# A change to a kernel

A Trainium2 kernel in Tile for eight cores. Each change is traced through the code before it is run; then its result is given, and at the end why.

## The inputs

From the reference program:

~~~python
kernel_name = 'mk_conv_seq_d1_conv_nhwc512_91566b'
~~~

The reference program's inputs, by name, type and shape, before any split over the cores:

~~~text
x: bfloat16 [8, 30, 30, 512]
L0_conv_w_q: bfloat16 [512, 512]
L0_conv_b_q: bfloat16 [512]
L0_conv_w_k: bfloat16 [512, 512]
L0_conv_b_k: bfloat16 [512]
L0_conv_w_v: bfloat16 [512, 512]
L0_conv_b_v: bfloat16 [512]
L0_conv_w_o: bfloat16 [512, 512]
L0_conv_b_o: bfloat16 [512]
L0_conv_dist_bias: bfloat16 [60, 8]
L0_conv_dir_bias: bfloat16 [16, 8]
L0_conv_ln1_g: bfloat16 [512]
L0_conv_ln1_b: bfloat16 [512]
L0_conv_w1: bfloat16 [512, 2048]
L0_conv_b1: bfloat16 [2048]
L0_conv_w2: bfloat16 [2048, 512]
L0_conv_b2: bfloat16 [512]
L0_conv_ln2_g: bfloat16 [512]
L0_conv_ln2_b: bfloat16 [512]
~~~

## The kernel

This version passes the check below.

~~~python
import numpy as np
import ml_dtypes
import concourse.bass as bass
import concourse.tile as tile
from concourse import mybir
from concourse.replica_groups import get_cc_xor_peer_info
BF = mybir.dt.bfloat16
F32 = mybir.dt.float32
AF = mybir.ActivationFunctionType
ALU = mybir.AluOpType
AX = mybir.AxisListType
G = 30
S = G * G
D = 512
NH = 8
DK = 64
FF = 2048
EPS = 1e-5
KT = 120
NKT = 8
SP = KT * NKT
BL = 450
OFF = (0, 128, 256, 322)
PITCH = 60
TR = 62
TN = TR * PITCH
ML = 43 * PITCH
QT = 90
MLQ = 30 * PITCH
BIAS_MAX = 8.0
INV_MIN, INV_MAX = 4e-31, 1.1e26
MW = 2592
GOOD = 2 * 128 * 64 + 2 * 76 * NH
def input_shard_spec():
    return {"x": (("core_a", "core_b", "hbm"), None, None, None)}
def _one_hot_bias_table(sign):
    a = np.arange(TR)[:, None]
    b = np.arange(PITCH)[None, :]
    dh = sign * (a - 29) + 0 * b
    dw = sign * (b - 29) + 0 * a
    dist = np.sqrt(dh.astype(np.float64) ** 2 + dw.astype(np.float64) ** 2)
    di = np.minimum(dist.astype(np.int64), 59)
    ang = np.arctan2(dh.astype(np.float64), dw.astype(np.float64)) + np.pi
    ri = (ang / (2.0 * np.pi) * 16.0).astype(np.int64) % 16
    ri = np.where((dh == 0) & (dw == 0), 0, ri)
    ok = (np.abs(dh) < G) & (np.abs(dw) < G)
    oh = np.zeros((76, TR, PITCH), np.float32)
    for i in range(TR):
        for j in range(PITCH):
            if ok[i, j]:
                oh[di[i, j], i, j] = 1.0
                oh[60 + ri[i, j], i, j] = 1.0
    return oh.reshape(76, TN).astype(ml_dtypes.bfloat16)
def kernel(tc, ins, outs):
    nc = tc.nc
    with (
        tc.sbuf_pool(name="const", bufs=1) as cp,
        tc.sbuf_pool(name="big", bufs=1) as bp,
        tc.sbuf_pool(name="lap", bufs=1) as lp,
        tc.sbuf_pool(name="lap2", bufs=1) as l2,
        tc.sbuf_pool(name="work", bufs=2) as wp,
        tc.sbuf_pool(name="small", bufs=4) as sp,
        tc.psum_pool(name="psS", bufs=3) as psS,
        tc.psum_pool(name="psM", bufs=1) as psM,
        tc.manual_schedule(engines={mybir.EngineType.PE, mybir.EngineType.SP}),
    ):
        _body(tc, nc, ins, outs, cp, bp, lp, l2, wp, sp, psS, psM)
def _body(tc, nc, ins, outs, cp, bp, lp, l2, wp, sp, psS, psM):
    x = ins["x"].rearrange("b h w d -> (b h w) d")
    out = outs[0].rearrange("b h w d -> b (h w) d")
    W = {k[len("L0_conv_"):]: v for k, v in ins.items() if k != "x"}
    onehot_d = nc.inline_tensor(_one_hot_bias_table(1), "bias_onehot")
    onehot_q_d = nc.inline_tensor(_one_hot_bias_table(-1), "bias_onehot_by_query")
    ident_d = nc.inline_tensor(np.eye(128, dtype=np.float32).astype(ml_dtypes.bfloat16), "ident128")
    tab_d = nc.dram_tensor("bias_exp_table", [NH, TN], BF)
    tabq_d = nc.dram_tensor("bias_table_by_query", [NH, TN], F32)
    ctx_d = nc.dram_tensor("ctx_rows", [S, D], BF)
    ident = cp.tile([128, 128], BF, name="ident")
    nc.scalar.dma_start(ident[:], ident_d[:])
    xs = lp.tile([KT, NKT, D], BF, name="xs", offset=0)
    for t in (0, 2, 4):
        nc.sync.dma_start(xs[:, t:t + 2, :], x[t * KT:(t + 2) * KT, :].rearrange("(t p) d -> p t d", p=KT))
    warm = cp.tile([128, 512], BF, name="warm")
    nc.vector.memset(warm[:], 0.0)
    def weight(pool, name, n, **kw):
        w = pool.tile([128, W[name].shape[0] // 128, n], BF, name="t_" + name, **kw)
        return w, W[name][:, :].rearrange("(k p) n -> p k n", p=128)
    wq, wq_d = weight(lp, "w_q", D, offset=24576)
    wk, wk_d = weight(lp, "w_k", D, offset=28672)
    wv, wv_d = weight(lp, "w_v", D, offset=32768)
    wo, wo_d = weight(bp, "w_o", D)
    w1, w1_d = weight(bp, "w1", FF)
    oh = lp.tile([76, TN], BF, name="oh", offset=8192)
    nc.scalar.dma_start(wq[:, :, 0:128], wq_d[:, :, 0:128])
    nc.gpsimd.dma_start(wk[:, :, 0:128], wk_d[:, :, 0:128])
    nc.sync.dma_start(oh[:], onehot_d[:])
    nc.sync.dma_start(xs[:, 6, :], x[6 * KT:7 * KT, :])
    nc.sync.dma_start(xs[0:60, 7, :], x[7 * KT:S, :])
    nc.sync.dma_start(wv[:], wv_d)
    tabs = cp.tile([76, NH], BF, name="tabs")
    def colvec(v):
        return v[:].rearrange("(n p) -> p n", p=128)
    casts = []
    def vec128(name, n, eng):
        raw = cp.tile([128, n], BF, name=name + "_r")
        eng.dma_start(raw[:], colvec(W[name]))
        v = cp.tile([128, n], F32, name=name + "_c")
        casts.append(lambda: nc.gpsimd.tensor_copy(v[:], raw[:]))
        return v
    def row128(name, eng):
        v = cp.tile([128, D], BF, name=name + "_b")
        h = W[name][:]
        eng.dma_start(v[:], bass.AP(h.tensor, h.offset, [[0, 128], [1, D]]))
        return v
    bqk = cp.tile([128, 2, 4], BF, name="bqk")
    nc.gpsimd.dma_start(bqk[:, 0, :], colvec(W["b_q"]))
    nc.gpsimd.dma_start(bqk[:, 1, :], colvec(W["b_k"]))
    nc.scalar.dma_start(tabs[0:60, :], W["dist_bias"][:, :])
    nc.scalar.dma_start(tabs[60:76, :], W["dir_bias"][:, :])
    bv = row128("b_v", nc.sync)
    nc.sync.dma_start(wq[:, :, 128:D], wq_d[:, :, 128:D])
    nc.sync.dma_start(wk[:, :, 128:D], wk_d[:, :, 128:D])
    bqs = cp.tile([128, 4], F32, name="bqs")
    bk = cp.tile([128, 4], F32, name="bk")
    KK = l2.tile([128, 4, SP], BF, name="KK", offset=0)
    Q = l2.tile([128, 4, S], BF, name="Q", offset=7680)
    VA = l2.tile([KT, NKT, NH, DK + 1], BF, name="VA", offset=14880)
    nc.vector.memset(KK[:, :, S:SP], 0.0)
    nc.gpsimd.memset(VA[:, 7, :, :], 0.0)
    nc.gpsimd.memset(VA[:, 0:7, :, DK:DK + 1], 1.0)
    nc.gpsimd.memset(VA[0:60, 7, :, DK:DK + 1], 1.0)
    eps = cp.tile([128, 1], F32, name="eps")
    nc.gpsimd.memset(eps[:], EPS)
    powm = cp.tile([128, 1], F32, name="powm")
    nc.gpsimd.memset(powm[:], -0.5)
    ones = cp.tile([KT, KT], F32, name="ones")
    nc.vector.memset(ones[:], -1.0 / KT)
    xT = lp.tile([128, 4, S], BF, name="xT", offset=36864)
    def keep_warm(n):
        ps = psS.tile([128, 2, 512], F32, name="ps_w", tag="s")
        for _ in range(n):
            nc.tensor.matmul(ps[:, 0, :], warm[:, 0:128], warm[:], start=True, stop=True)
    start = tc.manual_schedule(engines={mybir.EngineType.Activation, mybir.EngineType.DVE, mybir.EngineType.Pool})
    start.__enter__()
    keep_warm(5)
    gl = sp.tile([1, 1], F32, name="gl")
    nc.scalar.activation(gl[:], warm[0:1, 0:1], AF.Exp)
    def x_transposed(t):
        n = KT if t < 7 else 60
        if t % 4 < 2 or t > 3:
            ps = psM.tile([128, 4, 128], BF, name="ps_t", tag="mm" if t % 2 == 0 else "c")
        else:
            ps = psS.tile([128, 4, 128], BF, name="ps_t2", tag="s")
        for k in range(4):
            nc.tensor.transpose(ps[:, k, 0:n], xs[0:n, t, k * 128:(k + 1) * 128], ident[0:n, 0:n])
        dst, src = xT[:, :, t * KT:t * KT + n], ps[:, :, 0:n]
        nc.vector.tensor_copy(dst, src)
    nshift = cp.tile([KT, 4], F32, name="nshift")
    turn = {"both": True, "n": 0}
    def fill_tag():
        turn["n"] += turn["both"]
        return "c" if turn["both"] and turn["n"] % 2 == 0 else "mm"
    def proj_q(p, b):
        c = slice(b * BL, (b + 1) * BL)
        ps = psM.tile([128, 512], F32, name="ps_q", tag=fill_tag())
        for k in range(4):
            nc.tensor.matmul(ps[:, 0:BL], wq[:, k, p * 128:(p + 1) * 128], xT[:, k, c], start=(k == 0), stop=(k == 3))
        with tc.high_priority():
            nc.vector.tensor_scalar(Q[:, p, c], ps[:, 0:BL], 0.125, bqs[:, p:p + 1], ALU.mult, ALU.add)
    def proj_k(p, b):
        c = slice(b * BL, (b + 1) * BL)
        if p == 0 and b == 0:
            ps = psS.tile([128, 512], F32, name="ps_k0", tag="s")
        else:
            ps = psM.tile([128, 512], F32, name="ps_k", tag=fill_tag())
        for k in range(4):
            nc.tensor.matmul(ps[:, 0:BL], wk[:, k, p * 128:(p + 1) * 128], xT[:, k, c], start=(k == 0), stop=(k == 3))
        with tc.high_priority():
            nc.vector.tensor_scalar_add(KK[:, p, c], ps[:, 0:BL], bk[:, p:p + 1])
    top = {}
    def shift_max(p):
        top[p] = sp.tile([KT, 1], F32, name="cs", tag="cs")
        ps = psS.tile([128, 2, 512], F32, name="ps_e", tag="s")
        for e in range(2):
            r = slice(64 * e, 64 * e + 64)
            nc.tensor.matmul(ps[0:KT, e, 0:128], KK[r, p, KT:2 * KT], Q[r, p, 0:128], start=True, stop=True)
        with tc.high_priority():
            nc.vector.tensor_reduce(top[p][:], ps[0:KT, :, 0:128], AX.XY, ALU.max)
    def shift_mean(p):
        if p == 0:
            ps = psS.tile([128, 512], F32, name="ps_c0", tag="s")
        else:
            ps = psM.tile([128, 512], F32, name="ps_c", tag=fill_tag() if turn["both"] else "c")
        nc.tensor.matmul(ps[0:KT, 0:1], ones[:], top[p][:], start=True, stop=True)
        with tc.high_priority():
            nc.vector.tensor_copy(nshift[:, p:p + 1], ps[0:KT, 0:1])
    def v_tiles(t, p, m=2):
        c = slice(p * 128, (p + 1) * 128)
        ps = psM.tile([128, 4, 128], F32, name="ps_v", tag=fill_tag())
        for s in range(m):
            n = KT if t + s < 7 else 60
            for k in range(4):
                nc.tensor.matmul(ps[0:n, s, :], xT[:, k, (t + s) * KT:(t + s) * KT + n], wv[:, k, c],
                                 start=(k == 0), stop=(k == 3))
        b = bv[:, c]
        for n, w in ((KT, slice(0, m)),) if t + m < 8 else ((KT, slice(0, m - 1)), (60, slice(m - 1, m))):
            nt = w.stop - w.start
            nc.vector.tensor_tensor(VA[0:n, t + w.start:t + w.stop, 2 * p:2 * p + 2, 0:DK],
                                    ps[0:n, w, :].rearrange("p t (h d) -> p t h d", h=2),
                                    bass.AP(b.tensor, b.offset, [[b.ap[0][0], n], [0, nt], [DK, 2], [1, DK]]), ALU.add)
    te = lp.tile([NH, TN], BF, name="te", offset=16384)
    def bias_table(c):
        ps = psS.tile([128, 2, 512], F32, name="ps_b", tag="s")
        for s in range(2):
            o = (2 * c + s) * 465
            nc.tensor.matmul(ps[0:NH, s, 0:465], tabs[:], oh[:, o:o + 465], start=True, stop=True)
        nc.scalar.activation(te[:, 2 * c * 465:(2 * c + 2) * 465].rearrange("h (s n) -> h s n", s=2),
                             ps[0:NH, :, 0:465], AF.Exp)
    for t in range(4):
        x_transposed(t)
    nc.vector.tensor_scalar_mul(bqs[:], bqk[:, 0, :], 0.125)
    nc.vector.tensor_copy(bk[:], bqk[:, 1, :])
    proj_q(0, 0)
    proj_k(0, 0)
    x_transposed(4)
    x_transposed(5)
    shift_max(0)
    bias_table(0)
    bias_table(1)
    x_transposed(6)
    shift_mean(0)
    x_transposed(7)
    bias_table(2)
    bias_table(3)
    proj_k(0, 1)
    good = cp.tile([128, 4], F32, name="good")
    nc.gpsimd.memset(good[:], 0.0)
    junk = cp.tile([128, 64], BF, name="junk")
    def count_good(c, v, lim, op):
        np_, nf = v.shape
        nc.vector.tensor_scalar(junk[0:np_, 0:nf], v, lim, None, op, ALU.add, accum_out=good[0:np_, c:c + 1])
    count_good(0, tabs[:], -BIAS_MAX, ALU.is_ge)
    count_good(1, tabs[:], BIAS_MAX, ALU.is_le)
    nc.sync.dma_start(tab_d[:], te[:])
    th = tab_d[:]
    def bias_tile(p, b):
        m = l2.tile([KT, 2, MW], BF, name="M", tag="M", offset=23200, bufs=2)
        first = 15 * PITCH * (1 - b)
        for e in range(2):
            nc.sync.dma_start(m[:, e, 0:ML], bass.AP(th.tensor, th.offset + (2 * p + e) * TN + first,
                                                     [[PITCH, 4], [1, G], [1, ML]]))
        return m
    RL = cp.tile([128, 16, 4], F32, name="RL")
    last = {}
    def scores(n, t):
        p, b = units[n]
        ps = psS.tile([128, 2, 512], F32, name="ps_s", tag="s")
        for e in range(2):
            r = slice(64 * e, 64 * e + 64)
            nc.tensor.matmul(ps[0:KT, e, 0:BL], KK[r, p, t * KT:(t + 1) * KT], Q[r, p, b * BL:(b + 1) * BL],
                             start=True, stop=True)
        last["ps"] = ps
        return ps
    def weigh(n, t, ps, P, m):
        p, b = units[n]
        pv = P[:, :, t, :]
        nc.scalar.activation(pv, ps[0:KT, :, 0:BL], AF.Exp, bias=nshift[:, p:p + 1])
        o0 = (4 * t + 14) * PITCH + 29
        mv = bass.AP(m.tensor, m.offset + o0, [list(m.ap[0]), [MW, 2], [-PITCH, 15], [-1, G]])
        p4 = pv.rearrange("p e (a c) -> p e a c", c=G)
        eng = nc.gpsimd if t in ((1, 3, 5) if 0 < n < 6 else (1, 5) if n < 7 else ()) else nc.vector
        mults.append((n, lambda: eng.tensor_tensor(p4, p4, mv, ALU.mult)))
    mults = []
    def flush(keep=0):
        while len(mults) > keep:
            mults.pop(0)[1]()
    def group(n, g, P, m):
        pss = [scores(n, t) for t in (2 * g, 2 * g + 1)]
        for t, ps in zip((2 * g, 2 * g + 1), pss):
            weigh(n, t, ps, P, m)
    ctx = bp.tile([128, 8, D], BF, name="ctx")
    pend = []
    def drain(n_, pool=psM, tag="c"):
        for _ in range(n_):
            if not pend:
                return
            C, b, h, P, i = pend.pop(0)
            if C[0] is None:
                C[0] = pool.tile([128, 4, DK + 1], F32, name="C", tag=tag)
            o = OFF[i]
            c = C[0]
            for t in range(NKT):
                nc.tensor.matmul(c[:, i, :], P[:, h % 2, t, o:o + 128], VA[:, t, h, :], start=(t == 0), stop=(t == NKT - 1))
            if i == 3:
                r = RL[:, b * 8 + h, :]
                rb = bass.AP(r.tensor, r.offset, [list(r.ap[0]), list(r.ap[1]), [0, DK]])
                with tc.high_priority():
                    nc.vector.reciprocal(r, c[:, :, DK])
                    nc.vector.tensor_tensor(ctx[:, 4 * b:4 * b + 4, h * DK:(h + 1) * DK], c[:, :, 0:DK], rb, ALU.mult)
    def layer_norm_stats(y, act=False):
        st = sp.tile([128, 6], F32, name="st", tag="st")
        nc.vector.bn_stats(st[:], y)
        mv = sp.tile([128, 2], F32, name="mv", tag="mv")
        nc.vector.bn_aggr(mv[:], st[:])
        rs = sp.tile([128, 1], F32, name="rs", tag="rs")
        if act:
            nc.scalar.activation(rs[:], mv[:, 1:2], AF.Sqrt, bias=eps[:])
            nc.vector.reciprocal(rs[:], rs[:])
        else:
            nc.gpsimd.tensor_scalar_add(rs[:], mv[:, 1:2], EPS)
            nc.gpsimd.tensor_tensor(rs[:], rs[:], powm[:], ALU.pow)
        return mv, rs
    z1 = l2.tile([128, 8, D], BF, name="z1", offset=72736)
    res = l2.tile([128, 8, D], BF, name="res", offset=80928)
    aT = bp.tile([128, 4, S], BF, name="aT")
    xr = bp.tile([128, 8, D], BF, name="xr")
    cTs = [wp.tile([128, 4, 128], BF, name="cT%d" % i, bufs=1) for i in range(4)]
    def oproj_t(j, eng, pool=psM, tag="c"):
        ps = pool.tile([128, 2, 4, 128], BF, name="ps_ct", tag=tag)
        for e in range(2):
            for k in range(4):
                nc.tensor.transpose(ps[:, e, k, :], ctx[:, j + e, k * 128:(k + 1) * 128], ident[:])
        if eng is not None:
            for e in range(2):
                oproj_c(j, e, ps, eng)
        return ps
    def oproj_c(j, e, ps, eng):
        if eng is nc.vector:
            with tc.high_priority():
                nc.vector.tensor_copy(cTs[(j + e) % 4][:], ps[:, e, :, :])
        else:
            nc.scalar.activation(cTs[(j + e) % 4][:], ps[:, e, :, :], AF.Copy)
    def oproj_m(j, pool, tag, add=False):
        oproj_ln(j, oproj_mm(j, pool, tag, add))
    def oproj_mm(j, pool, tag, add=False, out=None):
        y = pool.tile([128, 512], F32, name="ps_o", tag=tag) if out is None else out
        if not add:
            nc.tensor.matmul(y[:], ident[:], xr[:, j, :], start=True, stop=False)
        for k in range(4):
            nc.tensor.matmul(y[:], cTs[j % 4][:, k, :], wo[:, k, :], start=(add and k == 0), stop=(k == 3))
        if add:
            ys = wp.tile([128, D], F32, name="y", tag="y")
            nc.vector.tensor_tensor(ys[:], y[:], xr[:, j, :], ALU.add)
            return ys
        return y
    def oproj_ln(j, y):
        oproj_apply(j, y, *oproj_stats(y))
    def oproj_stats(y):
        mv, rs = layer_norm_stats(y[:])
        nm = sp.tile([128, 1], F32, name="nmr", tag="nmr")
        nc.gpsimd.tensor_scalar(nm[:], mv[:, 0:1], rs[:], -1.0, ALU.mult, ALU.mult)
        return nm, rs
    def oproj_apply(j, y, nm, rs):
        nc.scalar.activation(z1[:, j, :], y[:], AF.Identity, bias=nm[:], scale=rs[:])
    def residual(b):
        for j in range(4 * b, 4 * b + 4):
            nc.vector.tensor_tensor(res[:, j, :], z1[:, j, :], vecs["g1r"][:], ALU.mult)
            nc.vector.tensor_tensor(res[:, j, :], res[:, j, :], vecs["b12"][:], ALU.add)
    def to_features(b, ks=range(4)):
        for k in ks:
            ps = psS.tile([128, 512], BF, name="ps_at", tag="s")
            for i, o in enumerate(OFF):
                nc.tensor.transpose(ps[:, o:o + 128], z1[:, 4 * b + i, k * 128:(k + 1) * 128], ident[:])
            if b == 0 and k % 2 == 0:
                nc.scalar.activation(aT[:, k, b * BL:(b + 1) * BL], ps[:, 0:BL], AF.Identity,
                                     bias=vecs["b1l"][:, k:k + 1], scale=vecs["g1"][:, k:k + 1])
            else:
                with tc.high_priority():
                    nc.vector.tensor_scalar(aT[:, k, b * BL:(b + 1) * BL], ps[:, 0:BL], vecs["g1"][:, k:k + 1],
                                            vecs["b1l"][:, k:k + 1], ALU.mult, ALU.add)
    def ffn1_mm(b, f, ps=None):
        if ps is None:
            ps = psS.tile([128, 2, 512], F32, name="ps_h", tag="s")
        for e in range(2):
            for k in range(4):
                nc.tensor.matmul(ps[:, e, 0:BL], w1[:, k, (f + e) * 128:(f + e + 1) * 128], aT[:, k, b * BL:(b + 1) * BL],
                                 start=(k == 0), stop=(k == 3))
        return ps
    def ffn1_act(hT, f, ps):
        for e in range(2):
            nc.scalar.activation(hT[:, f + e, :], ps[:, e, 0:BL], AF.Gelu, bias=vecs["bf1"][:, f + e:f + e + 1])
    def ffn1(b, hT, f):
        ffn1_act(hT, f, ffn1_mm(b, f))
    def ffn2(hT, j):
        o = OFF[j % 4]
        if j >= 4:
            return ffn2_last(hT, j)
        ps = psM.tile([128, 512], F32, name="ps_f", tag="mm" if j % 2 else "c")
        for f in range(16):
            nc.tensor.matmul(ps[:], hT[:, f, o:o + 128], w2[:, f, :], start=(f == 0), stop=(f == 15))
        y = wp.tile([128, D], F32, name="y2", tag="y")
        nc.vector.tensor_tensor(y[:], ps[:], res[:, j, :], ALU.add)
        mv, rs = layer_norm_stats(y[:], act=j >= 4)
        nc.vector.scalar_tensor_tensor(y[:], y[:], mv[:, 0:1], vecs["g2r"][:], ALU.subtract, ALU.mult)
        fin = z1[:, j, :]
        nc.vector.scalar_tensor_tensor(fin, y[:], rs[:], vecs["b2l"][:], ALU.mult, ALU.add)
        return fin
    def ffn2_last(hT, j):
        o = OFF[j % 4]
        y = wp.tile([128, D], F32, name="y2", tag="y")
        st = sp.tile([128, 4, 6], F32, name="st2", tag="st2")
        for e0, e1 in ((0, 3), (3, 4)):
            c = slice(128 * e0, 128 * e1)
            ps = psS.tile([128, 512], F32, name="ps_l", tag="s")
            for f in range(16):
                nc.tensor.matmul(ps[:, c], hT[:, f, o:o + 128], w2[:, f, c], start=(f == 0), stop=(f == 15))
            nc.vector.tensor_tensor(y[:, c], ps[:, c], res[:, j, c], ALU.add)
            for e in range(e0, e1):
                nc.vector.bn_stats(st[:, e, :], y[:, 128 * e:128 * e + 128])
        mv = sp.tile([128, 2], F32, name="mv", tag="mv")
        nc.vector.bn_aggr(mv[:], st[:])
        rs = sp.tile([128, 1], F32, name="rs", tag="rs")
        nc.scalar.activation(rs[:], mv[:, 1:2], AF.Sqrt, bias=eps[:])
        nc.vector.scalar_tensor_tensor(y[:], y[:], mv[:, 0:1], vecs["g2r"][:], ALU.subtract, ALU.mult)
        nc.vector.reciprocal(rs[:], rs[:])
        fin = z1[:, j, :]
        nc.vector.scalar_tensor_tensor(fin, y[:], rs[:], vecs["b2l"][:], ALU.mult, ALU.add)
        return fin
    vecs = {}
    def load_vecs():
        for k_, n in (("bo", "b_o"), ("g1r", "ln1_g"), ("b1r", "ln1_b"), ("b2", "b2"), ("g2r", "ln2_g"), ("b2l", "ln2_b")):
            vecs[k_] = row128(n, nc.sync)
        vecs["g1"] = vec128("ln1_g", 4, nc.sync)
        vecs["b1l"] = vec128("ln1_b", 4, nc.sync)
        vecs["bf1"] = vec128("b1", 16, nc.sync)
        vecs["b12"] = cp.tile([128, D], BF, name="b12")
        casts.append(lambda: nc.gpsimd.tensor_tensor(vecs["b12"][:], vecs["b1r"][:], vecs["b2"][:], ALU.add))
    def load_xr(b):
        nc.sync.dma_start(xr[:, 4 * b:4 * b + 3, :], x[b * BL:b * BL + 384, :].rearrange("(t p) d -> p t d", p=128))
        nc.sync.dma_start(xr[:, 4 * b + 3, :], x[b * BL + OFF[3]:b * BL + OFF[3] + 128, :])
    def add_bo(j):
        nc.gpsimd.tensor_tensor(xr[:, j, :], xr[:, j, :], vecs["bo"][:], ALU.add)
    LAG = {0: 9, 1: 9, 2: 9, 3: 9, 4: 6, 5: 4, 6: 5, 7: 3, 8: 3, 9: 4, 10: 4, 11: 3, 12: 2, 13: 1}
    units = [(p, b) for p in range(4) for b in range(2)]
    fill = {}
    def at(n, f, *a):
        fill.setdefault(n, []).append((f, a))
    for n, f, *a in (
            (0, v_tiles, 0, 0, 4), (1, proj_q, 0, 1), (2, v_tiles, 4, 0, 4),
            (3, proj_q, 1, 0), (4, proj_k, 1, 0), (5, v_tiles, 0, 1, 4), (6, proj_k, 1, 1), (6, shift_max, 1),
            (7, v_tiles, 4, 1, 4), (7, shift_mean, 1), (10, proj_q, 1, 1), (11, v_tiles, 0, 2), (12, proj_q, 2, 0), (13, proj_k, 2, 0),
            (14, v_tiles, 2, 2), (14, shift_max, 2), (15, proj_k, 2, 1), (15, shift_mean, 2),
            (18, proj_q, 2, 1), (19, v_tiles, 4, 2), (20, proj_q, 3, 0), (21, proj_k, 3, 0),
            (22, v_tiles, 6, 2), (22, shift_max, 3), (23, proj_k, 3, 1), (23, shift_mean, 3),
            (25, v_tiles, 0, 3), (26, proj_q, 3, 1), (27, v_tiles, 2, 3), (28, v_tiles, 4, 3, 4)):
        at((n, 1), f, *a)
    AV = {8: (4, 0), 9: (4, 0), 10: (1, 0), 11: (3, 0), 12: (1, 0), 13: (1, 0), 14: (2, 0),
          16: (4, 0), 17: (4, 0), 18: (1, 0), 19: (3, 0), 20: (1, 0), 21: (1, 0), 22: (2, 0),
          24: (4, 0), 25: (3, 0), 26: (1, 0), 27: (3, 0), 28: (1, 0), 29: (4, 0), 30: (4, 0)}
    w2 = None
    Ms = {}
    for n in range(2):
        Ms[n] = bias_tile(*units[n])
    load_vecs()
    for n, (p, b) in enumerate(units):
        if n not in Ms:
            Ms[n] = bias_tile(p, b)
        if n == 2:
            load_xr(0)
            load_xr(1)
        if n in (3, 4):
            for k in (2 * n - 6, 2 * n - 5):
                nc.sync.dma_start(w1[:, k, :], w1_d[:, k, :])
        if n == 5:
            nc.sync.dma_start(wo[:], wo_d)
        if n == 7:
            w2, w2_d = weight(lp, "w2", D, offset=24576)
        P = l2.tile([KT, 2, NKT, BL], BF, name="P%d" % (n % 3), tag="P%d" % (n % 3), offset=43936 + 14400 * (n % 3), bufs=1)
        for g in range(4 if n < 7 else 3):
            group(n, g, P, Ms[n][:])
            turn["both"] = 4 * n + g < 8
            before, behind = AV.get(4 * n + g, (0, 0))
            drain(before)
            for f, a in fill.pop((4 * n + g, 1), ()):
                f(*a)
            drain(behind)
            flush(LAG.get(4 * n + g, 0))
            if casts and 4 * n + g == 10:
                for f in casts:
                    f()
            for j in {15: (0,), 19: (1,), 23: (2,), 25: (3,), 27: (4,), 28: (5, 6), 29: (7,)}.get(4 * n + g, ()):
                add_bo(j)
            if n == 7 and g == 0:
                nc.sync.dma_start(w2[:], w2_d)
        for e in range(2):
            C = [None]
            pend.extend((C, b, 2 * p + e, P, i) for i in range(4))
    halves = cp.tile([128, 2], F32, name="halves")
    nc.gpsimd.memset(halves[:], 0.0)
    for e in range(2):
        nc.gpsimd.memset(halves[64 * e:64 * e + 64, e:e + 1], 1.0)
    one1 = cp.tile([128, 1], F32, name="one1")
    nc.gpsimd.memset(one1[:], 1.0)
    h0 = lp.tile([128, 16, BL], BF, name="hT0", offset=0)
    s6 = scores(7, 6)
    drain(4, psM, "mm")
    s7 = scores(7, 7)
    t0 = oproj_t(0, None)
    t2 = oproj_t(2, None, psM, "mm")
    for e in range(2):
        oproj_c(0, e, t0, nc.vector)
    weigh(7, 6, s6, P, Ms[7][:])
    flush()
    oproj_c(2, 0, t2, nc.vector)
    weigh(7, 7, s7, P, Ms[7][:])
    flush()
    oproj_c(2, 1, t2, nc.vector)
    nc.scalar.activation(gl[:], last["ps"][0:1, 0, 0:1], AF.Gelu)
    for j in range(3):
        oproj_m(j, psS, "s")
    drain(4)
    drain(4, psM, "mm")
    m3 = oproj_mm(3, psS, "s")
    t4 = oproj_t(4, None, psS, "s")
    t6 = oproj_t(6, None, psS, "s")
    a3 = oproj_stats(m3)
    for e in range(2):
        oproj_c(4, e, t4, nc.vector)
    for e in range(2):
        oproj_c(6, e, t6, nc.scalar)
    oproj_apply(3, m3, *a3)
    rl_all = RL[:].rearrange("p a b -> p (a b)")
    count_good(2, rl_all, INV_MIN, ALU.is_ge)
    count_good(3, rl_all, INV_MAX, ALU.is_le)
    m4 = oproj_mm(4, psM, "c")
    pg = psM.tile([128, 512], F32, name="ps_g", tag="mm")
    nc.tensor.matmul(pg[0:1, 0:4], one1[:], good[:], start=True, stop=True)
    cnt = cp.tile([1, 1], F32, name="cnt")
    nc.vector.tensor_reduce(cnt[:], pg[0:1, 0:4], AX.X, ALU.add)
    cnti = cp.tile([1, 1], mybir.dt.int32, name="cnti")
    nc.vector.tensor_copy(cnti[:], cnt[:])
    to_features(0, (0, 1))
    a4 = oproj_stats(m4)
    to_features(0, (2, 3))
    m5 = oproj_mm(5, psM, "mm")
    a5 = oproj_stats(m5)
    oproj_apply(4, m4, *a4)
    oproj_apply(5, m5, *a5)
    def exact_attention():
        ohq = lp.tile([76, TN], BF, name="ohq", offset=14432)
        nc.sync.dma_start(ohq[:], onehot_q_d[:])
        tq = l2.tile([NH, TN], F32, name="tq", offset=43936)
        for c in range(4):
            ps = psS.tile([128, 2, 512], F32, name="ps_bq", tag="s")
            for s in range(2):
                o = (2 * c + s) * 465
                nc.tensor.matmul(ps[0:NH, s, 0:465], tabs[:], ohq[:, o:o + 465], start=True, stop=True)
            nc.vector.tensor_copy(tq[:, 2 * c * 465:(2 * c + 2) * 465].rearrange("h (s n) -> h s n", s=2),
                                  ps[0:NH, :, 0:465])
        nc.sync.dma_start(tabq_d[:], tq[:])
        tqh = tabq_d[:]
        with tc.For_i(0, 4) as pair, tc.For_i(0, 2) as odd, tc.For_i(0, S // QT) as t:
            mq = l2.tile([QT, MLQ], F32, name="mq", offset=23200)
            sc = l2.tile([QT, S], F32, name="sc", offset=30400)
            pr = l2.tile([QT, S], BF, name="pr", offset=34016)
            pT = l2.tile([KT, NKT, QT], BF, name="pT", offset=35840)
            cf = l2.tile([QT, DK], BF, name="cf", offset=37280)
            kh = l2.tile([128, S], BF, name="kh", offset=37440)
            qh = l2.tile([128, QT], BF, name="qh", offset=39264)
            qm = l2.tile([128, QT], BF, name="qm", offset=39456)
            vh = l2.tile([KT, NKT, DK + 1], BF, name="vh", offset=39680)
            hm = l2.tile([128, 1], F32, name="hm", offset=40736)
            h = pair * 2 + odd
            nc.sync.dma_start(mq[:], bass.AP(tqh.tensor, tqh.offset + h * TN + t * (3 * PITCH),
                                             [[PITCH, 3], [1, G], [1, MLQ]]))
            nc.sync.dma_start(kh[:], KK[:, bass.ds(pair, 1), 0:S].rearrange("p o s -> p (o s)"))
            nc.sync.dma_start(qh[:], Q[:, bass.ds(pair, 1), bass.ds(t * QT, QT)].rearrange("p o s -> p (o s)"))
            nc.sync.dma_start(hm[:], halves[:, bass.ds(odd, 1)])
            nc.vector.tensor_scalar(qm[:], qh[:], hm[:], None, ALU.mult)
            nc.sync.dma_start(vh[:], VA[:, :, bass.ds(h, 1), :].rearrange("p t o d -> p t (o d)"))
            ps = psS.tile([128, 2, 512], F32, name="ps_x", tag="s")
            for s in range(2):
                nc.tensor.matmul(ps[0:QT, s, 0:BL], qm[:], kh[:, s * BL:(s + 1) * BL], start=True, stop=True)
            m = mq[:]
            for s in range(2):
                o0 = (29 - 15 * s) * PITCH + 29
                mv = bass.AP(m.tensor, m.offset + o0, [list(m.ap[0]), [-PITCH, 15], [-1, G]])
                nc.vector.tensor_tensor(sc[:, s * BL:(s + 1) * BL].rearrange("p (a c) -> p a c", c=G),
                                        ps[0:QT, s, 0:BL].rearrange("p (a c) -> p a c", c=G), mv, ALU.add)
            nm = sp.tile([QT, 1], F32, name="nm", tag="nm")
            nc.vector.tensor_reduce(nm[:], sc[:], AX.X, ALU.max, negate=True)
            nc.scalar.activation(pr[:], sc[:], AF.Exp, bias=nm[:])
            pt = psM.tile([128, NKT, 128], BF, name="ps_p", tag="mm")
            for c in range(NKT):
                w = KT if c < 7 else 60
                nc.tensor.transpose(pt[0:w, c, 0:QT], pr[:, c * KT:c * KT + w], ident[0:QT, 0:QT])
            nc.vector.tensor_copy(pT[:, 0:7, :], pt[0:KT, 0:7, 0:QT])
            nc.vector.tensor_copy(pT[0:60, 7, :], pt[0:60, 7, 0:QT])
            av = psM.tile([128, DK + 1], F32, name="ps_av", tag="c")
            for c in range(NKT):
                w = KT if c < 7 else 60
                nc.tensor.matmul(av[0:QT, :], pT[0:w, c, :], vh[0:w, c, :], start=(c == 0), stop=(c == NKT - 1))
            rl = sp.tile([QT, 1], F32, name="rlx", tag="rlx")
            nc.vector.reciprocal(rl[:], av[0:QT, DK:DK + 1])
            nc.vector.tensor_scalar(cf[:], av[0:QT, 0:DK], rl[:], None, ALU.mult)
            nc.sync.dma_start(ctx_d[bass.ds(t * QT, QT), bass.ds(h * DK, DK)], cf[:])
        for b in range(2):
            for i, o in enumerate(OFF):
                nc.sync.dma_start(ctx[:, 4 * b + i, :], ctx_d[b * BL + o:b * BL + o + 128, :])
    start.__exit__(None, None, None)
    ph0 = ffn1_mm(0, 0)
    ph2 = ffn1_mm(0, 2)
    ET = mybir.EngineType
    safe = nc.values_load(cnti[0:1, 0:1], engines=[ET.PE, ET.Activation, ET.DVE, ET.SP, ET.Pool])
    with tc.If(safe < GOOD, preferred_fallthrough_block=True):
        exact_attention()
        for j in range(0, 4, 2):
            oproj_t(j, nc.vector)
            oproj_m(j, psS, "s")
            oproj_m(j + 1, psS, "s")
        oproj_t(4, nc.vector)
        oproj_t(6, nc.vector)
        to_features(0)
        oproj_m(4, psM, "c")
        oproj_m(5, psM, "mm")
        ffn1_mm(0, 0, ph0)
        ffn1_mm(0, 2, ph2)
        nc.scalar.activation(gl[:], eps[0:1, :], AF.Gelu)
    ffn1_act(h0, 0, ph0)
    ffn1_act(h0, 2, ph2)
    land = l2.tile([128, 8, 7, D], BF, name="land", offset=0)
    h1 = l2.tile([128, 16, BL], BF, name="hT1", offset=57344)
    with tc.collective(replica_groups=[list(range(8))], shared_outs=[land[:]], sems=8) as cc:
        def send(j, fin):
            lo = 62 if j % 4 == 3 else 0
            r0 = (j // 4) * BL + OFF[j % 4]
            total = sum(bin(get_cc_xor_peer_info(r, r).peer_dma_mask).count("1") for r in range(1, 8))
            for arm in tc.SwitchCoreId([ET.Pool, ET.SP], n=128):
                rank = arm.logical % 8
                if rank:
                    to = get_cc_xor_peer_info(arm.logical, rank, node_id_4=arm.node_id_4)
                    cc.remote_dma(land[lo:128, j, rank - 1, :], fin[lo:128, :], remote_sem=cc.sems[j], pid=to.peer_pid,
                                  routing_id=to.peer_routing_id, dma_engine_mask=to.peer_dma_mask)
                else:
                    cc.wait_entry_barrier(synchronizes=[land[:, j, :, :]])
                    cc.wait_inc(cc.sems[j], total, acquire=[land[:, j, :, :]])
                    nc.sync.dma_start(out[1:8, r0 + lo:r0 + 128, :].rearrange("r p d -> p r d"), land[lo:128, j, :, :])
        def own_rows(j):
            lo = 62 if j % 4 == 3 else 0
            r0 = (j // 4) * BL + OFF[j % 4]
            nc.scalar.dma_start(out[0, r0 + lo:r0 + 128, :], z1[lo:128, j, :])
        oproj_m(6, psM, "c", True)
        ffn1(0, h0, 4)
        oproj_m(7, psM, "mm", True)
        ffn1(0, h0, 6)
        for f in range(8, 16, 2):
            ffn1(0, h0, f)
        residual(0)
        for i in range(4):
            send(i, ffn2(h0, i))
            if i == 0:
                residual(1)
            if i < 2:
                to_features(1, (2 * i, 2 * i + 1))
        for f in range(0, 16, 2):
            ffn1(1, h1, f)
            if f % 4 == 2:
                own_rows(f // 4)
        with tc.manual_schedule(engines={ET.Activation, ET.DVE}):
            for i in range(4, 8):
                send(i, ffn2(h1, i))
                own_rows(i)
~~~

## The check

Each version is built for the chip and then run in the instruction-level simulator with its race detector on. The run must end, and the outputs must be finite and agree with the reference within bounds. A version can fail by a data race, a semaphore race, a deadlock, NaN or inf, wrong values, a read of memory that it has not written, or a refusal by the build. The simulator fills memory that was never written with NaN and refuses most reads of bytes that still belong to an earlier tile. Tile gives a tile its slot at its first write; tiles of one tag take their slots in the order in which the code first writes them, while other ready work may be reordered; a deadlock over slots is found when the kernel is built.

## Change 1, to the kernel above

~~~diff
--- before.py
+++ after.py
@@ -180,7 +180,8 @@
     top = {}
     def shift_max(p):
         top[p] = sp.tile([KT, 1], F32, name="cs", tag="cs")
-        ps = psS.tile([128, 2, 512], F32, name="ps_e", tag="s")
+        ps = (psM.tile([128, 2, 256], F32, name="ps_e", tag=fill_tag()) if p == 1
+              else psS.tile([128, 2, 512], F32, name="ps_e", tag="s"))
         for e in range(2):
             r = slice(64 * e, 64 * e + 64)
             nc.tensor.matmul(ps[0:KT, e, 0:128], KK[r, p, KT:2 * KT], Q[r, p, 0:128], start=True, stop=True)
@@ -522,17 +523,17 @@
     rl_all = RL[:].rearrange("p a b -> p (a b)")
     count_good(2, rl_all, INV_MIN, ALU.is_ge)
     count_good(3, rl_all, INV_MAX, ALU.is_le)
-    m4 = oproj_mm(4, psM, "c")
+    m4 = oproj_mm(4, psM, "c", True)
     pg = psM.tile([128, 512], F32, name="ps_g", tag="mm")
     nc.tensor.matmul(pg[0:1, 0:4], one1[:], good[:], start=True, stop=True)
     cnt = cp.tile([1, 1], F32, name="cnt")
     nc.vector.tensor_reduce(cnt[:], pg[0:1, 0:4], AX.X, ALU.add)
     cnti = cp.tile([1, 1], mybir.dt.int32, name="cnti")
     nc.vector.tensor_copy(cnti[:], cnt[:])
-    to_features(0, (0, 1))
+    to_features(0, (0, 1, 2))
+    m5 = oproj_mm(5, psM, "mm", True)
+    to_features(0, (3,))
     a4 = oproj_stats(m4)
-    to_features(0, (2, 3))
-    m5 = oproj_mm(5, psM, "mm")
     a5 = oproj_stats(m5)
     oproj_apply(4, m4, *a4)
     oproj_apply(5, m5, *a5)
~~~

### Trace

1. Hunks, in order.
 - `shift_max`: for `p == 1` only, `ps_e` becomes a `psM` tile `[128, 2, 256]` F32 with tag `fill_tag()`; other pairs keep the `[128, 2, 512]` tile in `psS`. The matmuls and the reduce keep their text.
 - `m4` takes `add=True`: no identity matmul, `xr` added on DVE, result in SBUF tag `y`.
 - `to_features(0, ...)` is split as (0,1,2) then (3,). `m5` moves between them, also with `add=True`, and `a4` comes after both.

2. Size of the new tile. 2 × 256 × 4 = 2048 bytes, exactly one bank. The other `psM` tiles are at most 2 KiB (`ps_ct` is 2 × 4 × 128 × 2 = 2048), so the slot does not grow. `psS` is 3 × 4 KiB and `psM` 2 × 2 KiB, 16 KiB in all. Space closes.

3. Tags. `fill_tag` counts: `proj_q(0,0)` 1 mm, `proj_k(0,1)` 2 c, then groups 0 to 5 give 3 to 8 (mm, c, mm, c, mm, c). In group 6, `proj_k(1,1)` is 9 mm and `shift_max(1)` is 10 c. In group 7, `v_tiles(4,1,4)` is 11 mm and `shift_mean(1)` is 12 c. Could `shift_mean(1)` wait on its own predecessor for ever? It needs `ps_e` freed by `tensor_reduce(top[p]...)`, which is issued earlier and which it already needs for `top[1]`. No cycle. From group 8 `turn["both"]` is false, and the `drain` tile on "c" follows the copy to `nshift`. Closed.

4. The two matmuls into `ps_e`. For e=0, `r = slice(0, 64)`, operands on partitions 0–63, output `ps[0:120, 0, 0:128]`, bytes 0–511. For e=1, `r = slice(64, 128)`, operands on partitions 64–127, output `ps[0:120, 1, 0:128]`, bytes 1024–1535. In the `psS` form one e spans 512 × 4 = 2048 bytes, so e=0 and e=1 lie in two banks. In the new form both lie in one bank, on the same partitions 0–119 and so the same four quadrants.
 Does anything keep these two writes apart? Contraction is 64 rows from different start partitions, so they are row tiles 0 and 64 of the array. They are adjacent on PE with no data dependence, since their columns are disjoint. The Trainium skill's TensorE page says that matmuls in distinct row groups run concurrently, starting about 4 ns apart. Its PSUM page says that different row tiles may not access one bank at the same time, and that two such writes into one bank × quadrant raise `PSUM_COLLISION`, or give silently wrong sums for very small outputs. Tile gives two TensorE instructions in one tile queue order only, which does not cover row tiles. No wait stands between them. The suspicion stands: an unordered same-bank access.

5. Accumulation bits. The second `start=True` clears the bank's bits, not data; the first group is a single finished matmul, so no partial sum is lost by that alone. This closes and does not remove step 4.

6. The reduce. `ps[0:KT, :, 0:128]` reads both halves on DVE, after both PE writes through tile tracking; one PSUM input, SBUF output. Legal.

7. `m4` with `add`. `start=(add and k == 0)` opens the group at k=0. `tensor_tensor(ys, y, xr[:, 4, :])` takes one PSUM and one SBUF input. `xr[:, 4]` already holds `b_o` from `add_bo(4)` at group 27, and `add_bo(5)` ran at 28. The sum equals the identity-matmul form apart from rounding order. `cTs[0]` and `cTs[1]` come from `oproj_c(4, e, t4, ...)`, before. Closed.

8. Slots of tag `y`: `bufs=2`; `m4` and `m5` hold both until `oproj_apply(4)` and `oproj_apply(5)`. The next user is `oproj_m(6, ..., True)`, after the If. Inside the If, `oproj_m` runs without `add` and takes none. No deadlock.

9. Reordering. `to_features(0, ...)` reads `z1[:, 0..3]`, all applied before `m4`. `m5` on "mm" needs `pg` freed by the `cnt` reduce, earlier on DVE than k=1's feature copy. The `psS` ring is freed by evacuations of k=0 and k=1 that do not depend on `m5`. `a4` after `m5` only delays the apply. Closed.

10. Weighing. Hunk 2 holds. Hunk 1 puts row tiles 0 and 64 into one PSUM bank back to back, on every schedule because PE is in written order. It occurs in group 6, long before any output. Wrong values would be a lesser consequence, since `nshift` only shifts the exponent. The forecast is a PSUM bank conflict between two TensorE writes.

Verdict before the run: it fails with a data race (chance of passing: 6 in 100).

### Result

The version failed with a data race.

~~~text
concourse.bass_interp.WorkerRaceCondition: Worker process crashed during simulation: 1 (exit code 1), 2 (exit code 1), 3 (exit code 1), 4 (exit code 1), 5 (exit code 1), 6 (exit code 1), 7 (exit code 1), 8 (exit code 1)
Worker 1 raised bass_rust.PsumBankConflict: PSUM bank conflict (core 0): PE WRITE(ps_e_460) and the earlier PE WRITE(ps_e_460) both use PSUM bank 7, partitions 0-31, and nothing orders them: the earlier instruction is PE instruction #305 and engine PE is only synchronized with PE instructions through #287. PSUM collision: two Tensor Engine matmuls from different row tiles (stationary operands at SBUF partitions 0 and 64, tiling mode 64x128) write the same PSUM bank quadrant (partitions 0-119 and 0-119) without ordering. The PE array runs different row tiles of one tiling mode concurrently; on  [cut]
Prior Instruction I-461 :  PE Matmult wait:S[DVE_88]>=30 out=[dt.float32@ps_e_460_set:[[512, 120], [1, 128]]] in=[dt.bfloat16@Q_153_set+900:[[3600, 64], [1, 128]], dt.bfloat16@KK_152_set+1080:[[3840, 64], [1, 120]]] start_tensor_calc=True stop_tensor_calc=True tile_size=(64, 128) tile_position=(0, 0) ldweights=False  layer=timed_kernel
Current Instruction I-462 :  PE Matmult out=[dt.float32@ps_e_460_set+256:[[512, 120], [1, 128]]] in=[dt.bfloat16@Q_153_set+231300:[[3600, 64], [1, 128]], dt.bfloat16@KK_152_set+246840:[[3840, 64], [1, 120]]] start_tensor_calc=True stop_tensor_calc=True tile_size=(64, 128) tile_position=(64, 0) ldweights=False  update:S[PE_88]+=2 layer=timed_kernel
Prior Instruction Traceback:
File "kernel.py", line 67, in kernel
_body(tc, nc, ins, outs, cp, bp, lp, l2, wp, sp, psS, psM)
File "kernel.py", line 476, in _body
f(*a)
File "kernel.py", line 187, in shift_max
nc.tensor.matmul(ps[0:KT, e, 0:128], KK[r, p, KT:2 * KT], Q[r, p, 
~~~

## Trying a fix

Step 4 found this: I-461 at tile_position (0, 0) and I-462 at (64, 0), offset 256, both write ps_e_460 in bank 7 without ordering. The repair must give each row tile its own bank; two psM tiles do that and stay out of psS.

~~~diff
--- before.py
+++ after.py
@@ -181,6 +181,16 @@
     def shift_max(p):
         top[p] = sp.tile([KT, 1], F32, name="cs", tag="cs")
-        ps = (psM.tile([128, 2, 256], F32, name="ps_e", tag=fill_tag()) if p == 1
-              else psS.tile([128, 2, 512], F32, name="ps_e", tag="s"))
+        if p == 1:
+            pair_top = sp.tile([KT, 2], F32, name="cs2", tag="cs2", bufs=1)
+            for e in range(2):
+                r = slice(64 * e, 64 * e + 64)
+                pe = psM.tile([128, 512], F32, name="ps_e1", tag=fill_tag())
+                nc.tensor.matmul(pe[0:KT, 0:128], KK[r, p, KT:2 * KT], Q[r, p, 0:128], start=True, stop=True)
+                with tc.high_priority():
+                    nc.vector.tensor_reduce(pair_top[:, e:e + 1], pe[0:KT, 0:128], AX.X, ALU.max)
+            with tc.high_priority():
+                nc.vector.tensor_reduce(top[p][:], pair_top[:], AX.X, ALU.max)
+            return
+        ps = psS.tile([128, 2, 512], F32, name="ps_e", tag="s")
         for e in range(2):
             r = slice(64 * e, 64 * e + 64)
~~~

Fill counts 10 and 11 put the halves on c and mm, separate banks. Then v_tiles(4, 1, 4) takes c and shift_mean(1) takes mm; each earlier holder is evacuated by an earlier DVE instruction, so no slot cycle appears. PSUM keeps its 16 KiB, and SBUF gains one 8-byte-wide tile. The maximum is unchanged. The remaining risk is a hidden fault in the m4 and m5 reordering, which the trace's slot and dependency counts make unlikely. Chance of passing: 90 in 100.

The patched version passed the check.

The run confirms that two `psM` tiles, one per row tile, cure the conflict, and that nothing behind it in the kernel, `m4` and `m5` included, fails the check; the patched version was not run on a chip. The patch gives up the single reduce over both halves: three reduces now form `top[1]`. It also moves `v_tiles(4, 1, 4)` to "c" and `shift_mean(1)` to "mm". No hunk was tested alone.

## Why change 1 failed

The deciding rule is on the PSUM page of the Trainium skill: different row tiles of one tiling mode must not write one bank × quadrant at the same time. Queue order, all that Tile gives two TensorE instructions in one tile, does not prevent it. Before the change, the 2048 bytes of each `e` filled a bank of its own.

A chip would be harmed: that page measured error 1004 on trn2 for such pairs at four or more fp32 columns per matmul, and these write 128. This kernel on a chip: not run.

The trace in hindsight. Steps 4 and 5 decided it, and both hold: finished accumulation groups lose no partial sum, yet two unordered writes from different row tiles still collide in one bank × quadrant.

Step 9 holds in "`m5` on "mm" needs `pg` freed by the `cnt` reduce, earlier on DVE than k=1's feature copy": the reduce is written before that copy, and DVE keeps the written order there. Recounted for change 1, the size in step 2 and the tags in step 3 hold.

The failing run stopped at the conflict, so it did not settle the values in steps 7 and 9; a deadlock over slots, the matter of step 8 and part of step 9, would have been found when the kernel was built. The patched version keeps `m4` and `m5` with `True` and in their new order, and it passed, which agrees with those steps.

To carry over. When a PSUM tile holding outputs of matmuls from different row tiles of one tiling mode is shrunk or moved, compute the byte span of each output and check that no two row tiles share a bank × quadrant, or that a wait for the first write's completion or an explicit drain stands before the second. The fix's "must" is therefore too strict: separate banks are one repair, and such a wait, which was not tried here, is another.
